# A change to a kernel

A Trainium2 kernel in raw Bass. Each change is traced through the code before it is run; then its result is given, and at the end why.

## The inputs

From the reference program:

~~~python
kernel_name = 'mk_decoder_postln_d1_seqx_r4_2cb7d6'
~~~

The reference program's inputs, by name, type and shape:

~~~text
x: float32 [2, 512, 512]
ctx_2048: float32 [2, 1024, 512]
L0_attn_wq_codes: float32 [512, 2048]
L0_attn_wq_scales: float32 [16, 2048]
L0_attn_bq: float32 [2048]
L0_attn_wk_codes: float32 [512, 2048]
L0_attn_wk_scales: float32 [16, 2048]
L0_attn_bk: float32 [2048]
L0_attn_wv_codes: float32 [512, 2048]
L0_attn_wv_scales: float32 [16, 2048]
L0_attn_bv: float32 [2048]
L0_attn_wo_codes: float32 [2048, 512]
L0_attn_wo_scales: float32 [64, 512]
L0_attn_bo: float32 [512]
L0_xattn_W_qkv: float32 [1536, 512]
L0_xattn_W_o: float32 [512, 512]
L0_xattn_beta_q: float32 []
L0_xattn_beta_k: float32 []
L0_xattn_gate: float32 []
L0_xattn_log_tau: float32 []
L0_ffn_w_gate_up: float32 [4096, 512]
L0_ffn_w_down: float32 [512, 2048]
~~~

## The kernel

This version passes the check below. Parts that the changes do not touch are left out, as marked.

~~~python
from contextlib import ExitStack
import concourse.bass as bass
from concourse import mybir
F32 = mybir.dt.float32
F32R = mybir.dt.float32r
BF16 = mybir.dt.bfloat16
I32 = mybir.dt.int32
ALU = mybir.AluOpType
ACT = mybir.ActivationFunctionType
AX = mybir.AxisListType.X
NB, S, D = 2, 512, 512
NH, HD = 16, 128
SC = float(HD) ** -0.5
NK = 1024
TOPK = 54
NM = 16
EPS = 1e-5
class Queue:
    def __init__(self, sem):
        self.sem = sem
        self.items = []
        self.n = 0
    def add(self, fn, waits, inc):
        if inc:
            self.n += 1
        self.items.append((waits, fn, inc))
        return (self.sem, self.n)
    def emit(self, eng):
        reached = {}
        for waits, fn, inc in self.items:
            for sem, v in waits:
                if reached.get(id(sem), 0) < v:
                    reached[id(sem)] = v
                    eng.wait_ge(sem, v)
            if fn is None:
                continue
            ins = fn(eng)
            if inc:
                ins.then_inc(self.sem, 1)
def flat(ws):
    out = []
    for w in ws:
        if w is None:
            continue
        if isinstance(w, list):
            out += flat(w)
        else:
            out.append(w)
    return out
def decoder_layer(nc, xT, xn, wq, sq, wk, sk, wv, sv, wo, so, bqk, bv, bo,
                  xwq, xwo, ctxT, ctxn, scal, wg, wu, wd, out):
    with ExitStack() as top:
        def sem(name):
            return top.enter_context(nc.semaphore(name))
        pe, act, dve, pool = (Queue(sem(n)) for n in ("s_pe", "s_act", "s_dve", "s_pool"))
        sp = Queue(None)
        def op(q, fn, *waits):
            return q.add(fn, flat(waits), True)
        class Slot:
            def __init__(self, name):
                self.sem = sem(name)
                self.n = 0
            def load(self, dst, src, *waits):
                self.n += 1
                s = self.sem
                sp.add(lambda e: e.dma_start(dst, src).then_inc(s, 16), flat(waits), False)
                return (s, 16 * self.n)
        def mm(outp, pairs, *waits, start=True, stop=True, count=True, at={}):
            ws = flat(waits)
            k = len(pairs)
            for i, (a, b) in enumerate(pairs):
                st, sp_ = start and i == 0, stop and i == k - 1
                last = count and i == k - 1
                def f(e, a=a, b=b, st=st, sp_=sp_):
                    return e.matmul(outp, a, b, start=st, stop=sp_)
                tok = pe.add(f, (ws if i == 0 else []) + flat(at.get(i, [])), last)
            return tok
        regs = {}
        def mm_if(outp, pairs, extra, reg, flag, t_flag, *waits, at={}):
            pe.add(lambda e: e.load(regs[reg], flag), flat([t_flag]), False) if t_flag else None
            mm(outp, pairs[:-1], *waits, stop=False, count=False, at=at)
            def f(e):
                with e.If_ne(regs[reg], 0):
                    for a, b in extra:
                        e.matmul(outp, a, b, start=False, stop=False)
            pe.add(f, [], False)
            return mm(outp, pairs[-1:], at.get(len(pairs) - 1), start=False)
        def two(ah, al, bh):
            return [(al, bh), (ah, bh)]
        def three(ah, al, bh, bl):
            return [(al, bh), (ah, bh), (ah, bl)]
        P = [top.enter_context(nc.psum_tensor(f"p{i}", [128, 512], F32)) for i in range(8)]
        def sbt(ctx, name, shape, dt=F32):
            return ctx.enter_context(nc.sbuf_tensor(name, shape, dt))
        acc = sbt(top, "acc", [128, 8, 512])
        ident = sbt(top, "ident", [128, 128])
        bqk_t = sbt(top, "bqk_t", [128, 32])
        bv_t = sbt(top, "bv_t", [128, 16])
        nms = sbt(top, "nms", [128, 4])
        rs = sbt(top, "rs", [128, 4])
        ri = sbt(top, "ri", [128, 4])
        dm = sbt(top, "dm", [128, 1])
        eps_t = sbt(top, "eps_t", [128, 1])
        sc_t = sbt(top, "sc_t", [128, 4])
        cf = sbt(top, "cf", [128, 8])
        st6 = sbt(top, "st6", [128, 8, 6])
        mv = sbt(top, "mv", [128, 8, 2])
        sd = sbt(top, "sd", [128, 8])
        rstd = sbt(top, "rstd", [128, 8])
        m8 = sbt(top, "m8", [128, 2, 8])
        nmx = sbt(top, "nmx", [128, 8])
        ones = sbt(top, "ones", [128, 1])
        mag = sbt(top, "mag", [128, 48])
        fsum = sbt(top, "fsum", [1, 12, 4])
        flag = sbt(top, "flag", [1, 12])
        JA = sbt(top, "JA", [128, 512], BF16)
        rsx = sbt(top, "rsx", [128, 8])
        rix = sbt(top, "rix", [128, 8])
        t_id0 = op(pool, lambda e: e.memset(ident[:, :], 0.0))
        t_id = op(pool, lambda e: e.affine_select(
            out=ident[:, :], in_=ident[:, :], compare_op=ALU.not_equal, fill=1.0, base=0,
            pattern=[[-1, 128]], channel_multiplier=1), t_id0)
        t_one = op(pool, lambda e: e.memset(ones[:, :], 1.0))
        t_eps = op(pool, lambda e: e.memset(eps_t[:, :], EPS))
        R1 = sbt(top, "R1", [128, 3 * 4096], F32R)
        WV = sbt(top, "WV", [128, 2, 4, 512], F32R)
        V = sbt(top, "V", [128, 2, 2, 4, 512], F32R)
        XT = R1[:, 0:8192].rearrange("p (b x k c) -> p b x k c", b=2, x=2, k=4)
        WQK = R1[:, 8192:12288].rearrange("p (s w x k c) -> p s w x k c", s=2, w=2, x=2, k=4)
        RAW = sbt(top, "RAW", [128, 4, 512])
        SCL = sbt(top, "SCL", [128, 4, 512])
        SX0 = sbt(top, "SX0", [128, 1024])
        ph1 = ExitStack()
        QK = sbt(ph1, "QK", [128, 2, 2, 2, 512], F32R)
        PT = sbt(ph1, "PT", [128, 2, 4, 512], F32R)
        OT = sbt(ph1, "OT", [128, 4, 2, 512], F32R)
        WO = sbt(ph1, "WO", [128, 2, 2, 2, 512], F32R)
        PR = sbt(ph1, "PR", [128, 3, 512])
        BO = sbt(ph1, "BO", [128, 512])
        JK = sbt(ph1, "JK", [128, 512], BF16)
# ... lines 141 to 143 left out
        SX = sbt(ph2, "SX", [128, 7, 1024])
        SG = sbt(ph2, "SG", [128, 2, 512])
        CN = sbt(ph2, "CN", [128, 2, 2, 512], F32R)
        ph2.close()
        raw_s = [Slot(f"s_raw{i}") for i in range(4)]
        scl_s = [Slot(f"s_scl{i}") for i in range(4)]
        misc_s = Slot("s_misc")
        acc_s = [Slot(f"s_acc{b}") for b in range(2)]
        x_s = [Slot(f"s_x{i}") for i in range(8)]
        bo_s = Slot("s_bo")
        raw_free = [None] * 4
        npiece = [0]
        W = {}
        pend = []
        NJ = 32
        HB = [(2 * p + i, b) for p in range(6) for b in range(2) for i in range(2)]
        HB += [(12 + i, b) for b in range(2) for i in range(4)]
        WJ = []
        for j, (h, b) in enumerate(HB):
            WJ.append(WJ[j - 2] if j >= 2 and HB[j - 2][0] == h else j)
        AVEND = {(h // 4, b): j for j, (h, b) in enumerate(HB)}
        now = [0]
        checks, sums = [], []
        FL = {}
        def check_lo(key, lo, tl):
            checks.append((now[0], key, lo, tl))
        def run_checks(every=False):
            while checks and (every or checks[0][0] < now[0]):
                _, key, lo, tl = checks.pop(0)
                first, n, col, ts = FL.setdefault(key, (4 * len(FL), 4 if key[0] == "v" else 2, len(FL), []))
                m = mag[:, first + len(ts):first + len(ts) + 1]
                T[("JA",)] = op(act, lambda e, lo=lo, m=m: e.activation(JA[:, :], lo, ACT.Abs, accum_out=m),
                                tl, T.get(("JA",)))
                ts.append(T[("JA",)])
                if len(ts) == n:
                    sums.append((now[0], key))
        def run_sums():
            while sums and sums[0][0] < now[0]:
                _, key = sums.pop(0)
                first, n, col, ts = FL[key]
                k, ps = fbank()
                o = ps[0:1, 0:n]
                t = pe.add(lambda e, o=o, first=first, n=n: e.matmul(o, ones[:, 0:1], mag[:, first:first + n],
                                                                  start=True, stop=True),
                           flat([ts, t_one, bank[5 + k]]), True)
                t = op(act, lambda e, o=o, col=col, n=n: e.activation(fsum[:, col, 0:n], o, ACT.Copy,
                                                                       accum_out=flag[:, col:col + 1]), t)
                bank[5 + k] = t
                T[("flag", *key)] = t
        def flag_of(key):
            c = FL[key][2]
            return flag[0:1, c:c + 1].bitcast(I32), T[("flag", *key)]
        def piece_a(key, hi, lo, src, ssrc, sview, free, em, el):
            n = npiece[0]
            npiece[0] += 1
            k = n % 4
            td = raw_s[k].load(RAW[:, k, :], src, raw_free[k])
            ts = scl_s[k].load(SCL[:, k, 0:sview], ssrc, raw_free[k])
            raw = RAW[:, k, :]
            if sview == 128:
                rv = raw.rearrange("p (a c) -> p a c", a=4)
                sv_ = SCL[:, k, 0:128].unsqueeze(1).to_broadcast((128, 4, 128))
            else:
                rv, sv_ = raw, SCL[:, k, :]
            tm = op(em, lambda e: e.tensor_tensor(rv, rv, sv_, ALU.mult), td, ts)
            th = op(act, lambda e: e.activation(hi, raw, ACT.Copy), tm, free)
            def b():
                tl = op(el, lambda e: e.tensor_tensor(lo, raw, hi, ALU.subtract), th, free)
                raw_free[k] = tl
                W.setdefault(key, []).extend([th, tl])
                if key[0] != "qk":
                    check_lo(key, lo, tl)
            pend.append(b)
        def flush():
            while pend:
                pend.pop(0)()
        def prep_qk(j, w, em=None, el=None):
            h, s = HB[j][0], j % 2
            src, ss = ((wq, sq), (wk, sk))[w]
            hi = WQK[:, s, w, 0].rearrange("p a c -> p (a c)")
            lo = WQK[:, s, w, 1].rearrange("p a c -> p (a c)")
            piece_a(("qk", j, w), hi, lo, src[h], bc8(ss, h), 128, T.get(("proj", j - 2, w)),
                    em or pool, el or pool)
        def bc8(ss, h):
            return ss[:, h * 128:(h + 1) * 128].unsqueeze(1).to_broadcast((16, 8, 128))
        def prep_v(g, kt, em=None, el=None):
            ssrc = sv[:, g * 512:(g + 1) * 512].unsqueeze(1).to_broadcast((16, 8, 512))
            piece_a(("v", g), WV[:, 0, kt], WV[:, 1, kt], wv[g, kt], ssrc, 512,
                    T.get(("vproj", g - 1, 1)), em or pool, el or dve)
        def prep_o(h):
            s, i = (h // 2) % 2, h % 2
            ssrc = so[4 * h:4 * h + 4, :].unsqueeze(1).to_broadcast((4, 32, 512))
            piece_a(("o", h // 2), WO[:, s, i, 0], WO[:, s, i, 1], wo[h], ssrc, 512,
                    T.get(("woproj", h // 2 - 2, 1)), pool, pool)
        T = {}
        bank = [None] * 8
        nf = [0]
        def fbank():
            k = nf[0] % 3
            nf[0] += 1
            return k, P[5 + k][:, :]
        evac = []
        def proj_qk(j, w):
            b, s = HB[j][1], j % 2
            k, ps = fbank()
            pairs = []
            for kt in range(4):
                pairs += three(WQK[:, s, w, 0, kt], WQK[:, s, w, 1, kt], XT[:, b, 0, kt], XT[:, b, 1, kt])
            xt = T[("xt", b)]
            t = mm(ps, pairs, W[("qk", WJ[j], w)], bank[5 + k], at={3 * a: xt[2 * a:2 * a + 2] for a in range(4)})
            evac_qk(j, w, k, ps, t)
        def proj_first():
            (kq, pq), (kk, pk) = fbank(), fbank()
            for kt in range(4):
                xt = T[("xt", 0)][2 * kt:2 * kt + 2]
                tk = []
                for w, ps in ((0, pq), (1, pk)):
                    tk.append(mm(ps, three(WQK[:, 0, w, 0, kt], WQK[:, 0, w, 1, kt], XT[:, 0, 0, kt], XT[:, 0, 1, kt]),
                                 W[("qk", 0, w)], xt, start=kt == 0, stop=kt == 3))
            evac_qk(0, 0, kq, pq, tk[0])
            evac_qk(0, 1, kk, pk, tk[1])
        def evac_qk(j, w, k, ps, t):
            h, s = HB[j][0], j % 2
            T[("proj", j, w)] = t
            bias = bqk_t[:, w * 16 + h:w * 16 + h + 1]
            hi, lo = QK[:, s, w, 0], QK[:, s, w, 1]
            free = T.get(("S", 4 * (j - 2) + 3))
            th = op(act, lambda e: e.activation(hi, ps, ACT.Identity, bias=bias), t, free, T_BIAS)
            def lo_():
                tl = op(dve, lambda e: e.scalar_tensor_tensor(
                    out=lo, in0=ps, scalar=bias, in1=hi, op0=ALU.add, op1=ALU.subtract), th, free, T_BIAS)
                bank[5 + k] = [th, tl]
                T[("qk", j, w)] = [th, tl]
            evac.append(lo_)
        def proj_v(G, b, tt):
            k, ps = fbank()
            pairs, extra = [], []
            for kt in range(4):
                c = slice(tt * 128, (tt + 1) * 128)
                xh, xl = XT[:, b, 0, kt, c], XT[:, b, 1, kt, c]
                pairs += two(xh, xl, WV[:, 0, kt])
                extra.append((xh, WV[:, 1, kt]))
            wv_ = W[("v", G)]
            if G == b == 0:
                t = mm(ps, pairs + extra, T[("xt", b)], bank[5 + k],
                       at={**{2 * a: [wv_[2 * a]] for a in range(4)}, **{8 + a: [wv_[2 * a + 1]] for a in range(4)}})
            else:
                f, t_f = flag_of(("v", G))
                t = mm_if(ps, pairs, extra, "v", f, None if tt else t_f, T[("xt", b)], wv_, bank[5 + k])
            if tt == 3:
                T[("vproj", G, b)] = t
            hi, lo = V[:, b, 0, tt], V[:, b, 1, tt]
            free = T[("AV", AVEND[G - 1, b])] if G else None
            th = op(act, lambda e: e.activation(hi, ps, ACT.Copy), t, free)
            def lo_():
                tl = op(dve, lambda e: e.tensor_tensor(lo, ps, hi, ALU.subtract), th, free)
                bank[5 + k] = [th, tl]
                T.setdefault(("v", G, b), []).extend([th, tl])
            evac.append(lo_)
        def proj_o(q, tt):
# ... lines 304 to 307 left out
            for i in range(2):
                j = 2 * q + i
                c = slice(tt * 128, (tt + 1) * 128)
                pairs += two(OT[:, j % 4, 0, c], OT[:, j % 4, 1, c], WO[:, p % 2, i, 0])
                extra.append((OT[:, j % 4, 0, c], WO[:, p % 2, i, 1]))
            f, t_f = flag_of(("o", p))
            t = mm_if(ps, pairs, extra, "o", f, None if tt else t_f, W[("o", p)], T[("ot", 2 * q)], T[("ot", 2 * q + 1)],
                      bank[5 + k])
            if tt == 3:
                T[("woproj", p, b)] = T[("otfree", q)] = t
            a = acc[:, b * 4 + tt]
            def add_():
                r = b * 4 + tt
                ta = op(dve, lambda e: e.tensor_tensor(a, ps, a, ALU.add), t, T[("acc", r)])
                bank[5 + k] = ta
                T[("acc", r)] = ta
            evac.append(add_)
        def scores(i):
            j, qt = divmod(i, 4)
            s = j % 2
            c = slice(qt * 128, (qt + 1) * 128)
            ps = P[i % 2][:, :]
            T[("S", i)] = mm(ps, three(QK[:, s, 0, 0, c], QK[:, s, 0, 1, c], QK[:, s, 1, 0], QK[:, s, 1, 1]),
                             T[("qk", j, 0)], T[("qk", j, 1)], T.get(("exp", i - 2)))
            m = nms[:, i % 4:i % 4 + 1]
            tm = op(dve, lambda e: e.tensor_scalar(JK[:, :], ps, -SC, None, ALU.mult, ALU.min, accum_out=m),
                    T[("S", i)], T.get(("max", i - 1)), T.get(("exp", i - 4)))
            T[("max", i)] = tm
        def softexp(i):
            ps = P[i % 2][:, :]
            m = nms[:, i % 4:i % 4 + 1]
            T[("exp", i)] = op(act, lambda e: e.activation(
                PR[:, i % 3, :], ps, ACT.Exp, bias=m, scale=SC, accum_out=rs[:, i % 4:i % 4 + 1]),
                T[("max", i)], T.get(("T", i - 3)), T.get(("rec", i - 4)))
        def recip(i):
            T[("rec", i)] = op(dve, lambda e: e.reciprocal(ri[:, i % 4:i % 4 + 1], rs[:, i % 4:i % 4 + 1]),
                               T[("exp", i)], T.get(("norm", i - 4)))
        def norm(i):
            p = PR[:, i % 3, :]
            T[("norm", i)] = op(dve, lambda e: e.tensor_scalar(p, p, ri[:, i % 4:i % 4 + 1], None, ALU.mult),
                                T[("rec", i)])
        def transp(i):
            j, qt = divmod(i, 4)
            tp = P[2 + i % 2][:, :]
            free = T.get(("Tev", i - 2))
            for kt in range(4):
                c = slice(kt * 128, (kt + 1) * 128)
                t = pe.add(lambda e, c=c: e.transpose(tp[:, c], PR[:, i % 3, c], ident[:, :]),
                           flat([T[("norm", i)], free, t_id]) if kt == 0 else [], kt == 3)
            T[("T", i)] = t
            c = slice(qt * 128, (qt + 1) * 128)
            tv = tp.rearrange("p (a c) -> p a c", a=4)
            hi, lo = PT[:, 0, :, c], PT[:, 1, :, c]
            fr = T.get(("AV", j - 1))
            th = op(act, lambda e: e.activation(hi, tv, ACT.Copy), t, fr)
            def lo_():
                tl = op(dve, lambda e: e.tensor_tensor(lo, tv, hi, ALU.subtract), th, fr)
                T[("Tev", i)] = [th, tl]
            evac.append(lo_)
        def av(j):
# ... lines 368 to 377 left out
            hi, lo = OT[:, j % 4, 0], OT[:, j % 4, 1]
            fr = T.get(("otfree", j // 2 - 2))
            th = op(act, lambda e: e.activation(hi, ps, ACT.Identity, bias=bias), t, fr, T_BIAS)
            def lo_():
                tl = op(dve, lambda e: e.scalar_tensor_tensor(
                    out=lo, in0=ps, scalar=bias, in1=hi, op0=ALU.add, op1=ALU.subtract), th, fr, T_BIAS)
                T[("ot", j)] = [th, tl]
            evac.append(lo_)
        def evacs():
            while evac:
                evac.pop(0)()
        t_x = {}
        def load_x(b, kt):
            t_x[b, kt] = x_s[4 * b + kt].load(acc[:, 4 * b + kt], xT[b][:, kt * 512:(kt + 1) * 512])
        def split_x(b, kt):
            raw, hi, lo = acc[:, 4 * b + kt], XT[:, b, 0, kt], XT[:, b, 1, kt]
            td = t_x[b, kt]
            th = op(act, lambda e: e.activation(hi, raw, ACT.Copy), td)
            tl = op(dve, lambda e: e.tensor_tensor(lo, raw, hi, ALU.subtract), th)
            T.setdefault(("xt", b), []).extend([th, tl])
        def load_acc(b):
            t_acc[b] = acc_s[b].load(acc[:, 4 * b:4 * b + 4, :], xn[:, 4 * b:4 * b + 4, :], T[("xt", b)])
        t_acc = [None, None]
        def ln_stats(rows):
            ts = [op(dve, lambda e, r=r: e.bn_stats(st6[:, r, :], acc[:, r]), T[("acc", r)]) for r in rows]
            for r, t in zip(rows, ts):
                T[("mv", r)] = op(dve, lambda e, r=r: e.bn_aggr(mv[:, r, :], st6[:, r, :]), t)
        def ln_rstd(r0, n):
            t = op(act, lambda e: e.activation(sd[:, r0:r0 + n], mv[:, r0:r0 + n, 1], ACT.Sqrt, bias=eps_t[:, 0:1]),
                   [T[("mv", r)] for r in range(r0, r0 + n)], t_eps)
            t = op(dve, lambda e: e.reciprocal(rstd[:, r0:r0 + n], sd[:, r0:r0 + n]), t)
            for r in range(r0, r0 + n):
                T[("rstd", r)] = t
        def ln_apply(r):
            a = acc[:, r]
            T[("acc", r)] = op(dve, lambda e: e.tensor_scalar(
                a, a, mv[:, r, 0:1], rstd[:, r:r + 1], ALU.subtract, ALU.mult), T[("rstd", r)])
        def act_table(f):
            op(act, lambda e: e.activation(dm[:, 0:1], eps_t[:, 0:1], f), t_eps, T.get(("dm",)))
            T[("dm",)] = (act.sem, act.n)
        stage = {"n": 0, "free": [None, None]}
        def staged(ps, hi, lo, t, free, four=False):
            s = stage["n"] % 2
            stage["n"] += 1
            buf = SG[:, s, :]
            if four:
                buf = buf.rearrange("p (a c) -> p a c", a=4)
            tc = op(act, lambda e: e.activation(buf, ps, ACT.Copy), t, stage["free"][s], free, T[("otfree", 15)])
            th = op(act, lambda e: e.activation(hi, ps, ACT.Copy), t, free)
            tl = op(pool, lambda e: e.tensor_tensor(lo, buf, hi, ALU.subtract), tc, th, free)
            stage["free"][s] = tl
            return [tc, th], [th, tl]
        def direct(ps, hi, lo, t, free):
            th = op(act, lambda e: e.activation(hi, ps, ACT.Copy), t, free)
            tl = op(dve, lambda e: e.tensor_tensor(lo, ps, hi, ALU.subtract), th, free)
            return [th, tl], [th, tl]
        def to_T(r, dst, k, into, evac_, free=None):
            tp = P[k][:, :]
            for kt in range(4):
# ... lines 437 to 446 left out
            T.setdefault(into, []).extend(done)
        def conv(hi, lo, src, free):
            k = npiece[0] % 4
            npiece[0] += 1
            td = raw_s[k].load(RAW[:, k, :], src, raw_free[k])
            raw = RAW[:, k, :]
            th = op(act, lambda e: e.activation(hi, raw, ACT.Copy), td, free)
            tl = op(pool, lambda e: e.tensor_tensor(lo, raw, hi, ALU.subtract), th, free)
            raw_free[k] = tl
            return [th, tl]
        XW = WV
        QX = V
        X2T = R1[:, 0:4096].rearrange("p (x k c) -> p x k c", x=2, k=4)
        OX = X2T
        CT0 = R1[:, 4096:12288].rearrange("p (k x c) -> p k x c", k=4, x=2)
        PX = R1[:, 4096:12288].rearrange("p (x k c) -> p x k c", x=2, k=8)
        CT1 = C1[:, :].rearrange("p (k x c) -> p k x c", k=4, x=2)
        CT = (CT0, CT1)
        WD = C1[:, 0:3072].rearrange("p (s x c) -> p s x c", s=3, x=2)
        HH = C1[:, 3072:5120].rearrange("p (s x c) -> p s x c", s=2, x=2)
        CN2 = C1[:, 5120:8192].rearrange("p (s x c) -> p s x c", s=3, x=2)
        WF = V[:, 0].rearrange("p x k c -> p (x k c)").rearrange("p (s x c) -> p s x c", s=4, x=2)
        X3 = (V[:, 1], R1[:, 4096:8192].rearrange("p (x k c) -> p x k c", x=2, k=4))
        HF = SX0[:, :].rearrange("p (s c) -> p s c", s=2)
        SCLW = SCL[:, :, :].rearrange("p (s a) c -> p s (a c)", s=2)
        WX = (SCLW[:, 0, :], SX[:, 0, :])
        def load_xw(src, kt, free):
            T.setdefault(("xw", src), []).extend(
                conv(XW[:, 0, kt], XW[:, 1, kt], (xwq, xwo)[src][:, kt], free))
        def load_ct(b, n, free):
            kt, c = n // 2, slice((n % 2) * 512, (n % 2 + 1) * 512)
            T.setdefault(("ct", b), []).extend(conv(CT[b][:, kt, 0, c], CT[b][:, kt, 1, c], ctxT[b][:, kt, c], free))
# ... lines 479 to 492 left out
        def sx(n):
            return (SX0[:, :], SCLW[:, 1, :])[n] if n < 2 else SX[:, n - 1, :]
# ... lines 495 to 548 left out
        def run(k):
            for _ in range(k):
                next(gen, None)
        def until(n):
            while ("rix", n) not in T:
                next(gen, None)
# ... lines 555 to 570 left out
        def cn(s, x):
            return CN[:, s, x] if s < 2 else CN2[:, s - 2, x]
        def load_cn():
            n = cn_n[0]
            if n == 32:
                return
            cn_n[0] += 1
            b, kt, s = n // 16, n % 8, n % 5
            free = T.get(("cnuse", n - 5))
            if n < 2:
                free = [T[("TE", 127)], T[("bo",)]]
            elif n < 5:
                free = T[("xsl", 1)]
            T[("cn", n)] = conv(cn(s, 0), cn(s, 1), ctxn[b, kt], free)
        def avx(n, ms, banks, q):
            b, kt, s = n // 16, n % 8, n % 5
            px = [T[("ptx", 4 * b + i)] for i in range(q.start // 128, q.stop // 128)]
            for m, k in zip(ms, banks):
                c = slice(m * 128, (m + 1) * 128)
                t = mm(P[k][:, q], three(cn(s, 0)[:, c], cn(s, 1)[:, c], PX[:, 0, kt, q], PX[:, 1, kt, q]),
                       T[("cn", n)], px, bank[k] if kt == 0 and q.start == 0 else None, start=kt == 0, stop=kt == 7)
                T[("avm", m)] = t
            T[("cnuse", n)] = t
        def ox(b, ms, banks, q):
            for m, k in zip(ms, banks):
                bk, T[("ox", b, m, q.start)] = direct(P[k][:, q], OX[:, 0, m, q], OX[:, 1, m, q], T[("avm", m)], None)
                bank[k] = bk
# ... lines 598 to 608 left out
            bank[k] = T[("acc", r)] = op(dve, lambda e: e.scalar_tensor_tensor(
                out=a, in0=ps, scalar=rix[:, r:r + 1], in1=a, op0=ALU.mult, op1=ALU.add), t, T[("acc", r)], T[("rix", r)])
        def ln2(b, half, steps=0):
            r = 4 * b + 2 * half
            ln_stats([r, r + 1])
            run(steps)
            ln_rstd(r, 2)
            ln_apply(r)
            ln_apply(r + 1)
        def x3t(b, tt, k):
            to_T(4 * b + tt, X3[b], k, ("x3", b, tt // 2), "direct", T[("xsl", 1)])
        def load_gu(n):
            if n < 2 * NM:
                m, s = n % NM, n % 2
                free = T[("gu", n - 2)] if n > 1 else T[("xsl", 0)]
                T[("wf", n)] = [conv(WF[:, 2 * s + i, 0], WF[:, 2 * s + i, 1], src, free)
                                for i, src in enumerate((wg[m], wu[m]))]
        def load_wd(n):
            if n < 2 * NM:
                free = T[("down", n - 3)] if n > 2 else T[("xsl", 1)]
                T[("wd", n)] = conv(WD[:, n % 3, 0], WD[:, n % 3, 1], wd[n % NM], free)
        def gu(n, banks, halves=(0, 1)):
            b, s = n // NM, n % 2
            c = slice(halves[0] * 256, halves[-1] * 256 + 256)
            for i in range(2):
                k = banks[i]
                pairs = []
                for kt in range(4):
                    d = slice(kt * 128, (kt + 1) * 128)
                    pairs += three(WF[:, 2 * s + i, 0, d], WF[:, 2 * s + i, 1, d], X3[b][:, 0, kt, c], X3[b][:, 1, kt, c])
                T[("g", n, i)] = mm(P[k][:, c], pairs, T[("wf", n)][i], [T[("x3", b, h)] for h in halves],
                                    bank[k] if halves[0] == 0 else None)
            T[("gu", n)] = T[("g", n, 1)]
        def act_gu(n, banks):
            s = n % 2
            kg, ku = banks
            g, u = P[kg][:, :], P[ku][:, :]
            hf, hi, lo = HF[:, s, :], HH[:, s, 0, :], HH[:, s, 1, :]
            fr = [T.get(("down", n - 2)), T[("xsl", 1)]]
            t = op(act, lambda e: e.activation(hf, g, ACT.Silu), T[("g", n, 0)], T.get(("hl", n - 2)), T[("TX", 1)])
            bank[kg] = t
            t = op(dve, lambda e: e.tensor_tensor(hf, u, hf, ALU.mult), T[("g", n, 1)], t)
            bank[ku] = t
            a = op(act, lambda e: e.activation(hi, hf, ACT.Copy), t, fr)
            T[("hl", n)] = [a, op(dve, lambda e: e.tensor_tensor(lo, hf, hi, ALU.subtract), a, fr)]
        def down(n):
            m, s = n % NM, n % 2
            for tt in range(4):
                c = slice(tt * 128, (tt + 1) * 128)
                t = mm(P[tt][:, :], three(HH[:, s, 0, c], HH[:, s, 1, c], WD[:, n % 3, 0], WD[:, n % 3, 1]),
                       T[("hl", n)], T[("wd", n)], bank[tt] if m == 0 else None, start=m == 0, stop=m == NM - 1)
                T[("dn", tt)] = t
            T[("down", n)] = t
        out_s = Slot("s_out")
        def ffn_end(b):
            act_table(ACT.Sqrt)
            for tt in range(4):
                r = 4 * b + tt
                a, ps = acc[:, r], P[tt][:, :]
                bank[tt] = T[("acc", r)] = op(dve, lambda e, a=a, ps=ps: e.tensor_tensor(a, ps, a, ALU.add),
                                              T[("dn", tt)], T[("acc", r)])
            ln_stats(range(4 * b, 4 * b + 4))
            ln_rstd(4 * b, 4)
            for r in range(4 * b, 4 * b + 4):
                ln_apply(r)
                T[("out",)] = out_s.load(out[r], acc[:, r], T[("acc", r)])
        prep_qk(0, 0, dve, dve)
        load_x(0, 0)
        prep_qk(0, 1, dve, dve)
        for kt in range(1, 4):
            load_x(0, kt)
        flush()
        for kt in range(4):
            split_x(0, kt)
        t_b = misc_s.load(bqk_t[:, :], bqk)
        t_b = misc_s.load(bv_t[:, :], bv)
        T_BIAS = misc_s.load(sc_t[:, :], scal)
        prep_v(0, 0, pool, dve)
        prep_v(0, 1, pool, dve)
        proj_first()
        evacs()
        scores(0)
        scores(1)
        softexp(0)
        softexp(1)
        flush()
        prep_v(0, 2, pool, dve)
        prep_v(0, 3, dve, dve)
        flush()
        for kt in range(4):
            load_x(1, kt)
        recip(0)
        norm(0)
        prep_qk(1, 0)
        prep_qk(1, 1)
        for tt in range(4):
            proj_v(0, 0, tt)
            evacs()
        flush()
        t_bo = bo_s.load(BO[:, :], bo.to_broadcast((128, 512)))
        def add_bo(r):
            T[("acc", r)] = T[("bo",)] = op(pool, lambda e: e.tensor_tensor(acc[:, r], acc[:, r], BO[:, :], ALU.add),
                                            t_acc[r // 4], t_bo)
        g_, lt, bq_, bk_ = (sc_t[:, i:i + 1] for i in range(4))
        t = op(act, lambda e: e.activation(cf[:, 0:1], g_, ACT.Exp, scale=-1.0), T_BIAS)
        t2 = op(act, lambda e: e.activation(cf[:, 1:2], lt, ACT.Exp))
        t = op(dve, lambda e: e.tensor_scalar(cf[:, 2:3], cf[:, 0:1], 1.0, None, ALU.add), t)
        t = op(dve, lambda e: e.reciprocal(cf[:, 3:4], cf[:, 2:3]), t)
        ta = op(dve, lambda e: e.tensor_scalar(cf[:, 4:5], cf[:, 3:4], -1.0, 1.0, ALU.mult, ALU.add), t)
        tb = op(dve, lambda e: e.tensor_scalar(cf[:, 5:6], cf[:, 3:4], bq_, None, ALU.mult), t)
        t = op(dve, lambda e: e.scalar_tensor_tensor(out=cf[:, 6:7], in0=cf[:, 4:5], scalar=bk_,
                                                     in1=cf[:, 5:6], op0=ALU.mult, op1=ALU.add), ta, tb)
        T_CF = op(dve, lambda e: e.tensor_scalar(cf[:, 7:8], cf[:, 6:7], cf[:, 1:2], float(D) ** -0.5,
                                                 ALU.mult, ALU.mult), t, t2)
        for i in range(4 * NJ):
            j, qt = divmod(i, 4)
            now[0] = i
            if i + 1 < 4 * NJ:
                recip(i + 1)
            if qt < 2 and j + 1 < NJ:
                proj_qk(j + 1, qt)
            if i + 1 < 4 * NJ:
# ... lines 731 to 737 left out
            if qt >= 2:
                u = j % 8
                if u < 2 and j >= 8:
                    proj_v(j // 8, 1, 2 * u + qt - 2)
                elif 1 <= j <= 2:
                    proj_v(0, 1, 2 * j + qt - 4)
                elif u >= 6 and j < 24:
                    proj_v(j // 8 + 1, 0, 2 * (u - 6) + qt - 2)
            if qt < 3:
                transp(i)
            if i + 2 < 4 * NJ:
                scores(i + 2)
            run_sums()
            evacs()
            if i + 2 < 4 * NJ:
                softexp(i + 2)
            run_checks()
            todo = []
            if j % 8 in (4, 5) and qt < 2 and j < 24:
                todo.append(lambda: prep_v(j // 8 + 1, 2 * (j % 8 - 4) + qt))
            if qt < 2 and j + 2 < NJ and WJ[j + 2] == j + 2:
                todo.append(lambda: prep_qk(j + 2, qt))
            if qt >= 2 and (j % 4 == 0 and j < 28 or j == 26):
                todo.append(lambda: prep_o((j // 2 if j < 24 else j - 12) + qt - 2))
            if not todo:
                flush()
            for f in todo:
                f()
                while len(pend) > 1:
                    pend.pop(0)()
            if j == 0 and qt < 2:
                split_x(1, 2 * qt)
                split_x(1, 2 * qt + 1)
            if j == 0 and qt == 3:
                load_acc(0)
                load_acc(1)
            if j in (1, 3):
                add_bo(2 * (j - 1) + qt)
            if j in (28, 29) and qt >= 2:
                load_xw(0, 2 * (j - 28) + qt - 2, T[("vproj", 3, 1)])
            if (j, qt) == (29, 0):
# ... lines 779 to 796 left out
            if i == 125:
                T_SCL = list(raw_free)
# ... lines 799 to 812 left out
        ALL, LEFT, RIGHT = slice(0, 512), slice(0, 256), slice(256, 512)
# ... lines 814 to 819 left out
        bank[4] = T[("ot", NJ - 1)]
# ... lines 821 to 866 left out
        for kt in range(4):
# ... lines 868 to 877 left out
        for kt in range(8):
# ... lines 879 to 902 left out
        for kt in range(8):
# ... lines 904 to 930 left out
        def tx_pair(n):
            until(n)
            for hf in range(2):
                tx(n, hf, 6 + hf)
        def avx1(part, kts):
            ms = (2 * part, 2 * part + 1)
            for kt in kts:
                avx(16 + 8 * part + kt, ms, (6, 7), ALL)
                load_cn()
                run(1)
            if kts[-1] == 7:
                ox(1, ms, (6, 7), ALL)
        def x3_pair(half):
            x3t(1, 2 * half, 6)
            x3t(1, 2 * half + 1, 7)
        def wo_pair(half):
            w_o(1, 2 * half, 6)
            w_o(1, 2 * half + 1, 7)
            ln2(1, half)
        before = {7: lambda: tx_pair(5), 12: lambda: tx_pair(7), 14: lambda: wo_pair(0), 15: lambda: x3_pair(0)}
        after = {6: lambda: tx_pair(4), 11: lambda: tx_pair(6), 12: lambda: avx1(0, range(8)),
                 13: lambda: avx1(1, range(8)), 14: lambda: wo_pair(1), 15: lambda: x3_pair(1)}
        for n in range(2, 2 * NM + 1):
            if n in before:
                before[n]()
            if n < 2 * NM:
                banks = (4, 5) if n % 2 or 6 <= n < NM else (6, 7)
                gu(n, banks)
                act_gu(n, banks)
# ... lines 960 to 967 left out
            if n % NM == 0:
                ffn_end(n // NM - 1)
        sp.add(None, [T[("out",)]], False)
        block = top.enter_context(nc.Block())
        @block.sync
        def _(e):
            sp.emit(e)
        @block.tensor
        def _(e):
            regs.update((n, e.alloc_register("lo_" + n)) for n in ("v", "o"))
            pe.emit(e)
        @block.vector
        def _(e):
            dve.emit(e)
        @block.scalar
        def _(e):
            act.emit(e)
        @block.gpsimd
        def _(e):
            pool.emit(e)
def kernel(**inputs):
    import numpy as np
    import concourse.bacc as bacc
    from concourse import mybir as mb
    from concourse.bass_utils import run_bass_kernel_spmd
    a = {k: np.asarray(v) for k, v in inputs.items()}
    def qk(w):
        return w.reshape(16, 4, 8, 16, 128).transpose(3, 0, 2, 1, 4).reshape(16, 128, 512)
    def rows(w):
        return w.reshape(4, 128, -1).transpose(1, 0, 2)
    x, ctx = a["x"], a["ctx_2048"]
    gu = a["L0_ffn_w_gate_up"]
    def inner(w):
        return w.reshape(16, 128, 4, 128).transpose(0, 3, 2, 1).reshape(16, 128, 512)
    arrays = {
        "xT": x.reshape(2, 512, 16, 4, 8).transpose(0, 2, 4, 3, 1).reshape(2, 128, 2048),
        "xn": x.reshape(8, 128, 512).transpose(1, 0, 2),
        "wq": qk(a["L0_attn_wq_codes"]), "sq": a["L0_attn_wq_scales"],
        "wk": qk(a["L0_attn_wk_codes"]), "sk": a["L0_attn_wk_scales"],
        "wv": a["L0_attn_wv_codes"].reshape(16, 4, 8, 4, 512).transpose(3, 1, 0, 2, 4).reshape(4, 4, 128, 512),
        "sv": a["L0_attn_wv_scales"],
        "wo": a["L0_attn_wo_codes"].reshape(16, 128, 512), "so": a["L0_attn_wo_scales"],
        "bqk": np.concatenate([a["L0_attn_bq"].reshape(16, 128).T, a["L0_attn_bk"].reshape(16, 128).T], axis=1),
        "bv": a["L0_attn_bv"].reshape(16, 128).T,
        "bo": a["L0_attn_bo"].reshape(1, 512),
        "xwq": rows(a["L0_xattn_W_qkv"][:512].T), "xwo": rows(a["L0_xattn_W_o"].T),
        "ctxT": ctx.reshape(2, 1024, 4, 128).transpose(0, 3, 2, 1), "ctxn": ctx.reshape(2, 8, 128, 512),
        "scal": np.broadcast_to(np.stack([a["L0_xattn_gate"], a["L0_xattn_log_tau"], a["L0_xattn_beta_q"],
                                          a["L0_xattn_beta_k"]]).reshape(1, 4), (128, 4)),
        "wg": inner(gu[:2048]), "wu": inner(gu[2048:]),
        "wd": a["L0_ffn_w_down"].T.reshape(16, 128, 512),
    }
    nc = bacc.Bacc("TRN2", target_bir_lowering=False, num_devices=1)
    sent, args = {}, {}
    for name, v in arrays.items():
        v = np.ascontiguousarray(v)
        sent["in_" + name] = v
        args[name] = nc.dram_tensor("in_" + name, v.shape, mb.dt.from_np(v.dtype), kind="ExternalInput").ap()
    args["out"] = nc.dram_tensor("out_x", (8, 128, 512), mb.dt.float32, kind="ExternalOutput").ap()
    decoder_layer(nc, **args)
    r = run_bass_kernel_spmd(nc, [sent], core_ids=[0])
    return r.results[0]["out_x"].reshape(2, 512, 512)
~~~

## The check

Each version is built for the chip and then run in the instruction-level simulator with its race detector on. The run must end, and the outputs must be finite and agree with the reference within bounds. A version can fail by a data race, a semaphore race, a deadlock, NaN or inf, wrong values, a read of memory that it has not written, or a refusal by the build. The simulator fills memory that was never written with NaN and refuses most reads of bytes that still belong to an earlier tile.

## Change 1, to the kernel above

~~~diff
--- before.py
+++ after.py
@@ -48,7 +48,7 @@
             out.append(w)
     return out
 def decoder_layer(nc, xT, xn, wq, sq, wk, sk, wv, sv, wo, so, bqk, bv, bo,
-                  xwq, xwo, ctxT, ctxn, scal, wg, wu, wd, out):
+                  xwq, xwo, ctxT, ctxn, scal, wg, wu, wd, rq, rk, out):
     with ExitStack() as top:
         def sem(name):
             return top.enter_context(nc.semaphore(name))
@@ -110,9 +110,11 @@
         m8 = sbt(top, "m8", [128, 2, 8])
         nmx = sbt(top, "nmx", [128, 8])
         ones = sbt(top, "ones", [128, 1])
-        mag = sbt(top, "mag", [128, 48])
-        fsum = sbt(top, "fsum", [1, 12, 4])
-        flag = sbt(top, "flag", [1, 12])
+        mag = sbt(top, "mag", [128, 8, 4])
+        fsum = sbt(top, "fsum", [1, 4])
+        flag = sbt(top, "flag", [1, 32])
+        bqs = sbt(top, "bqs", [128, 32])
+        ssc = sbt(top, "ssc", [128, 2])
         JA = sbt(top, "JA", [128, 512], BF16)
         rsx = sbt(top, "rsx", [128, 8])
         rix = sbt(top, "rix", [128, 8])
@@ -151,6 +153,7 @@
         acc_s = [Slot(f"s_acc{b}") for b in range(2)]
         x_s = [Slot(f"s_x{i}") for i in range(8)]
         bo_s = Slot("s_bo")
+        scr_s = [Slot(f"s_scr{w}") for w in range(2)]
         raw_free = [None] * 4
         npiece = [0]
         W = {}
@@ -170,35 +173,35 @@
         def run_checks(every=False):
             while checks and (every or checks[0][0] < now[0]):
                 _, key, lo, tl = checks.pop(0)
-                first, n, col, ts = FL.setdefault(key, (4 * len(FL), 4 if key[0] == "v" else 2, len(FL), []))
-                m = mag[:, first + len(ts):first + len(ts) + 1]
+                n, col, ts = FL.setdefault(key, (4 if key[0] == "v" else 2, len(FL), []))
+                m = mag[:, col % 8, len(ts):len(ts) + 1]
                 T[("JA",)] = op(act, lambda e, lo=lo, m=m: e.activation(JA[:, :], lo, ACT.Abs, accum_out=m),
-                                tl, T.get(("JA",)))
+                                tl, T.get(("JA",)), T.get(("flag", col - 8)))
                 ts.append(T[("JA",)])
                 if len(ts) == n:
                     sums.append((now[0], key))
         def run_sums():
             while sums and sums[0][0] < now[0]:
                 _, key = sums.pop(0)
-                first, n, col, ts = FL[key]
+                n, col, ts = FL[key]
                 k, ps = fbank()
                 o = ps[0:1, 0:n]
-                t = pe.add(lambda e, o=o, first=first, n=n: e.matmul(o, ones[:, 0:1], mag[:, first:first + n],
-                                                                  start=True, stop=True),
+                t = pe.add(lambda e, o=o, col=col, n=n: e.matmul(o, ones[:, 0:1], mag[:, col % 8, 0:n],
+                                                                 start=True, stop=True),
                            flat([ts, t_one, bank[5 + k]]), True)
-                t = op(act, lambda e, o=o, col=col, n=n: e.activation(fsum[:, col, 0:n], o, ACT.Copy,
-                                                                       accum_out=flag[:, col:col + 1]), t)
-                bank[5 + k] = t
-                T[("flag", *key)] = t
+                t = op(act, lambda e, o=o, col=col, n=n: e.activation(fsum[:, 0:n], o, ACT.Copy,
+                                                                       accum_out=flag[:, col:col + 1]),
+                       t, T.get(("flag", col - 1)))
+                bank[5 + k] = T[("flag", col)] = t
         def flag_of(key):
-            c = FL[key][2]
-            return flag[0:1, c:c + 1].bitcast(I32), T[("flag", *key)]
-        def piece_a(key, hi, lo, src, ssrc, sview, free, em, el):
+            c = FL[key][1]
+            return flag[0:1, c:c + 1].bitcast(I32), T[("flag", c)]
+        def piece_a(key, hi, lo, src, ssrc, sview, free, em, el, ready=None):
             n = npiece[0]
             npiece[0] += 1
             k = n % 4
             td = raw_s[k].load(RAW[:, k, :], src, raw_free[k])
-            ts = scl_s[k].load(SCL[:, k, 0:sview], ssrc, raw_free[k])
+            ts = scl_s[k].load(SCL[:, k, 0:sview], ssrc, raw_free[k], ready)
             raw = RAW[:, k, :]
             if sview == 128:
                 rv = raw.rearrange("p (a c) -> p a c", a=4)
@@ -211,19 +214,19 @@
                 tl = op(el, lambda e: e.tensor_tensor(lo, raw, hi, ALU.subtract), th, free)
                 raw_free[k] = tl
                 W.setdefault(key, []).extend([th, tl])
-                if key[0] != "qk":
-                    check_lo(key, lo, tl)
+                if key[:2] != ("qk", 0):
+                    check_lo(key[:2], lo, tl)
             pend.append(b)
         def flush():
             while pend:
                 pend.pop(0)()
         def prep_qk(j, w, em=None, el=None):
             h, s = HB[j][0], j % 2
-            src, ss = ((wq, sq), (wk, sk))[w]
+            src, ss = ((wq, rq if h else sq), (wk, rk if h else sk))[w]
             hi = WQK[:, s, w, 0].rearrange("p a c -> p (a c)")
             lo = WQK[:, s, w, 1].rearrange("p a c -> p (a c)")
             piece_a(("qk", j, w), hi, lo, src[h], bc8(ss, h), 128, T.get(("proj", j - 2, w)),
-                    em or pool, el or pool)
+                    em or pool, el or pool, T[("scr", w)] if h else None)
         def bc8(ss, h):
             return ss[:, h * 128:(h + 1) * 128].unsqueeze(1).to_broadcast((16, 8, 128))
         def prep_v(g, kt, em=None, el=None):
@@ -246,11 +249,16 @@
         def proj_qk(j, w):
             b, s = HB[j][1], j % 2
             k, ps = fbank()
-            pairs = []
+            pairs, extra = [], []
             for kt in range(4):
-                pairs += three(WQK[:, s, w, 0, kt], WQK[:, s, w, 1, kt], XT[:, b, 0, kt], XT[:, b, 1, kt])
-            xt = T[("xt", b)]
-            t = mm(ps, pairs, W[("qk", WJ[j], w)], bank[5 + k], at={3 * a: xt[2 * a:2 * a + 2] for a in range(4)})
+                wh, wl, xh, xl = WQK[:, s, w, 0, kt], WQK[:, s, w, 1, kt], XT[:, b, 0, kt], XT[:, b, 1, kt]
+                pairs += [(wh, xh), (wh, xl)]
+                extra.append((wl, xh))
+            if j < 2 or HB[j][0] == 0:
+                t = mm(ps, pairs + extra, W[("qk", WJ[j], w)], T[("xt", b)], bank[5 + k])
+            else:
+                f, t_f = flag_of(("qk", WJ[j]))
+                t = mm_if(ps, pairs, extra, "qk", f, None if w else t_f, W[("qk", WJ[j], w)], T[("xt", b)], bank[5 + k])
             evac_qk(j, w, k, ps, t)
         def proj_first():
             (kq, pq), (kk, pk) = fbank(), fbank()
@@ -265,10 +273,10 @@
         def evac_qk(j, w, k, ps, t):
             h, s = HB[j][0], j % 2
             T[("proj", j, w)] = t
-            bias = bqk_t[:, w * 16 + h:w * 16 + h + 1]
+            bias = (bqs if h else bqk_t)[:, w * 16 + h:w * 16 + h + 1]
             hi, lo = QK[:, s, w, 0], QK[:, s, w, 1]
             free = T.get(("S", 4 * (j - 2) + 3))
-            th = op(act, lambda e: e.activation(hi, ps, ACT.Identity, bias=bias), t, free, T_BIAS)
+            th = op(act, lambda e: e.activation(hi, ps, ACT.Identity, bias=bias), t, free, T_BIAS, T.get(("bqs",)) if h else None)
             def lo_():
                 tl = op(dve, lambda e: e.scalar_tensor_tensor(
                     out=lo, in0=ps, scalar=bias, in1=hi, op0=ALU.add, op1=ALU.subtract), th, free, T_BIAS)
@@ -330,14 +338,16 @@
             T[("S", i)] = mm(ps, three(QK[:, s, 0, 0, c], QK[:, s, 0, 1, c], QK[:, s, 1, 0], QK[:, s, 1, 1]),
                              T[("qk", j, 0)], T[("qk", j, 1)], T.get(("exp", i - 2)))
             m = nms[:, i % 4:i % 4 + 1]
-            tm = op(dve, lambda e: e.tensor_scalar(JK[:, :], ps, -SC, None, ALU.mult, ALU.min, accum_out=m),
+            nsc = ssc[:, 1:2] if HB[j][0] else -SC
+            tm = op(dve, lambda e: e.tensor_scalar(JK[:, :], ps, nsc, None, ALU.mult, ALU.min, accum_out=m),
                     T[("S", i)], T.get(("max", i - 1)), T.get(("exp", i - 4)))
             T[("max", i)] = tm
         def softexp(i):
             ps = P[i % 2][:, :]
+            sc = ssc[:, 0:1] if HB[i // 4][0] else SC
             m = nms[:, i % 4:i % 4 + 1]
             T[("exp", i)] = op(act, lambda e: e.activation(
-                PR[:, i % 3, :], ps, ACT.Exp, bias=m, scale=SC, accum_out=rs[:, i % 4:i % 4 + 1]),
+                PR[:, i % 3, :], ps, ACT.Exp, bias=m, scale=sc, accum_out=rs[:, i % 4:i % 4 + 1]),
                 T[("max", i)], T.get(("T", i - 3)), T.get(("rec", i - 4)))
         def recip(i):
             T[("rec", i)] = op(dve, lambda e: e.reciprocal(ri[:, i % 4:i % 4 + 1], rs[:, i % 4:i % 4 + 1]),
@@ -396,7 +406,8 @@
             tl = op(dve, lambda e: e.tensor_tensor(lo, raw, hi, ALU.subtract), th)
             T.setdefault(("xt", b), []).extend([th, tl])
         def load_acc(b):
-            t_acc[b] = acc_s[b].load(acc[:, 4 * b:4 * b + 4, :], xn[:, 4 * b:4 * b + 4, :], T[("xt", b)])
+            t_acc[b] = acc_s[b].load(acc[:, 4 * b:4 * b + 4, :], xn[:, 4 * b:4 * b + 4, :], T[("xt", b)],
+                                    T[("scr", 0)], T[("scr", 1)], T[("bqs",)], T[("ssc",)])
         t_acc = [None, None]
         def ln_stats(rows):
             ts = [op(dve, lambda e, r=r: e.bn_stats(st6[:, r, :], acc[:, r]), T[("acc", r)]) for r in rows]
@@ -672,6 +683,50 @@
             for r in range(4 * b, 4 * b + 4):
                 ln_apply(r)
                 T[("out",)] = out_s.load(out[r], acc[:, r], T[("acc", r)])
+        sr = acc[:, 0].rearrange("p (w c) -> p w c", w=2)
+        sx_ = acc[:, 1].rearrange("p (w c) -> p w c", w=2)
+        tiny = acc[:, 2, 0:64].rearrange("p (n c) -> p n c", c=2)
+        tinyi = acc[:, 2, 0:64].bitcast(I32).rearrange("p (n c) -> p n c", c=2)
+        ref, dif, neq, cm, tmp, cc, rc = (tiny[:, i] for i in range(7))
+        refi, cmi, mski, k1 = tinyi[:, 0], tinyi[:, 3], tinyi[:, 7], tinyi[:, 8, 0:1]
+        t_k1 = op(pool, lambda e: e.memset(k1, 0x7FFFFF))
+        def factor_load():
+            t = None
+            for w, ss in enumerate((sq, sk)):
+                misc_s.load(sr[:, w], ss.rearrange("a (b c) -> (a b) c", c=256))
+                t = misc_s.load(ref[:, w:w + 1], ss[0:1, 0:1].to_broadcast((128, 1)))
+            return t
+        def factor(t_s):
+            td = []
+            for w in range(2):
+                a, x = sr[:, w].bitcast(I32), sx_[:, w].bitcast(I32)
+                t = op(dve, lambda e, a=a, x=x, w=w: e.tensor_tensor(
+                    x, a, refi[:, w:w + 1].to_broadcast((128, 256)), ALU.bitwise_xor), t_s)
+                t = op(dve, lambda e, x=x: e.tensor_tensor(x, x, k1.to_broadcast((128, 256)), ALU.bitwise_and), t, t_k1)
+                td.append(op(dve, lambda e, x=x, w=w: e.tensor_reduce(dif[:, w:w + 1], x, AX, ALU.max), t))
+            k, ps = fbank()
+            t = pe.add(lambda e: e.matmul(ps[:, 0:2], ones[:, 0:1].to_broadcast((128, 128)), dif, start=True, stop=True),
+                       flat([td, t_one, bank[5 + k]]), True)
+            tn = op(dve, lambda e: e.tensor_scalar(neq, ps[:, 0:2], 0.0, None, ALU.is_gt), t)
+            bank[5 + k] = tn
+            t = op(dve, lambda e: e.tensor_scalar(mski, neq, 8388607.0, -8388608.0, ALU.mult, ALU.add), tn)
+            for w in range(2):
+                a = sr[:, w].bitcast(I32)
+                tm = op(dve, lambda e, a=a, w=w: e.tensor_tensor(
+                    a, a, mski[:, w:w + 1].to_broadcast((128, 256)), ALU.bitwise_and), t)
+                T[("scr", w)] = scr_s[w].load((rq, rk)[w].rearrange("a (b c) -> (a b) c", c=256), sr[:, w], tm)
+            t = op(dve, lambda e: e.tensor_tensor(cmi, refi, k1.to_broadcast((128, 2)), ALU.bitwise_and), t_s, t_k1)
+            one_i = ones[:, 0:1].bitcast(I32).to_broadcast((128, 2))
+            t = op(dve, lambda e: e.tensor_tensor(cmi, cmi, one_i, ALU.bitwise_or), t, t_one)
+            t1 = op(dve, lambda e: e.tensor_scalar(tmp, cm, -1.0, 1.0, ALU.mult, ALU.add), t)
+            t1 = op(dve, lambda e: e.tensor_tensor(tmp, tmp, neq, ALU.mult), t1, tn)
+            tc = op(dve, lambda e: e.tensor_tensor(cc, tmp, cm, ALU.add), t1)
+            tr = op(dve, lambda e: e.reciprocal(rc, cc), tc)
+            for w in range(2):
+                T[("bqs",)] = op(dve, lambda e, w=w: e.tensor_scalar(
+                    bqs[:, w * 16:w * 16 + 16], bqk_t[:, w * 16:w * 16 + 16], rc[:, w:w + 1], None, ALU.mult), tr, T_BIAS)
+            t = op(dve, lambda e: e.tensor_scalar(ssc[:, 0:1], cc[:, 0:1], cc[:, 1:2], SC, ALU.mult, ALU.mult), tc)
+            T[("ssc",)] = op(dve, lambda e: e.tensor_scalar(ssc[:, 1:2], ssc[:, 0:1], -1.0, None, ALU.mult), t)
         prep_qk(0, 0, dve, dve)
         load_x(0, 0)
         prep_qk(0, 1, dve, dve)
@@ -695,8 +750,10 @@
         prep_v(0, 2, pool, dve)
         prep_v(0, 3, dve, dve)
         flush()
+        t_s = factor_load()
         for kt in range(4):
             load_x(1, kt)
+        factor(t_s)
         recip(0)
         norm(0)
         prep_qk(1, 0)
@@ -755,8 +812,8 @@
             todo = []
             if j % 8 in (4, 5) and qt < 2 and j < 24:
                 todo.append(lambda: prep_v(j // 8 + 1, 2 * (j % 8 - 4) + qt))
-            if qt < 2 and j + 2 < NJ and WJ[j + 2] == j + 2:
-                todo.append(lambda: prep_qk(j + 2, qt))
+            if qt >= 2 and j + 3 < NJ and WJ[j + 3] == j + 3:
+                todo.append(lambda: prep_qk(j + 3, qt - 2))
             if qt >= 2 and (j % 4 == 0 and j < 28 or j == 26):
                 todo.append(lambda: prep_o((j // 2 if j < 24 else j - 12) + qt - 2))
             if not todo:
@@ -974,7 +1031,7 @@
             sp.emit(e)
         @block.tensor
         def _(e):
-            regs.update((n, e.alloc_register("lo_" + n)) for n in ("v", "o"))
+            regs.update((n, e.alloc_register("lo_" + n)) for n in ("qk", "v", "o"))
             pe.emit(e)
         @block.vector
         def _(e):
@@ -1023,6 +1080,8 @@
         v = np.ascontiguousarray(v)
         sent["in_" + name] = v
         args[name] = nc.dram_tensor("in_" + name, v.shape, mb.dt.from_np(v.dtype), kind="ExternalInput").ap()
+    for name in ("rq", "rk"):
+        args[name] = nc.dram_tensor(name, (16, 2048), mb.dt.float32, kind="Internal").ap()
     args["out"] = nc.dram_tensor("out_x", (8, 128, 512), mb.dt.float32, kind="ExternalOutput").ap()
     decoder_layer(nc, **args)
     r = run_bass_kernel_spmd(nc, [sent], core_ids=[0])
~~~

### Trace

1. Hunks in order.
- Signature gains `rq, rk`, internal DRAM tensors (16, 2048).
- `mag` becomes [128, 8, 4], `fsum` [1, 4], `flag` [1, 32]; `bqs` [128, 32] and `ssc` [128, 2] are new.
- `scr_s`, two new DMA semaphores.
- `run_checks`, `run_sums`, `flag_of`: row `col % 8`, tokens under `("flag", col)`.
- `piece_a` gains `ready`; lo checks now cover qk pieces with j > 0; `prep_qk` reads `rq`/`rk` for h > 0.
- `proj_qk` uses `mm_if` for h > 0; `evac_qk` takes bias from `bqs`; `scores` and `softexp` take scale from `ssc`.
- `load_acc` gains four waits.
- `factor_load` and `factor` use `acc[:, 0]`, `acc[:, 1]` and 64 columns of `acc[:, 2]`, one bank from `fbank`, and `misc_s`.
- Startup calls `factor_load()` and `factor(t_s)`; `prep_qk` in the loop moves to `j + 3`, `qt >= 2`; a "qk" register; DRAM tensors for `rq`, `rk`.

2. The flag ring. For `col` 8, `m = mag[:, 0, ...]` waits `T.get(("flag", 0))`, the ACT copy issued after the ones-matmul that reads row 0. That copy waits for the matmul, so overwriting row 0 is ordered. Columns: 4 v groups, 8 o pairs, and qk keys for j with a new head. Of 32 j values, 16 have a new head; j = 0 and 1 need care. `HB` begins (0,0), (1,0), (0,1), (1,1), so `WJ[1] = 1`, key ("qk", 1) is checked, j = 0 is excluded. That gives 15 qk keys, 27 columns in total, inside 32. The shared `fsum` is ordered through `("flag", col - 1)`. Closed.

3. Flag for j = 1: `if j < 2 or HB[j][0] == 0` takes the full product, so no flag is needed there. For j = 3, `flag_of(("qk", 1))` is first read near i = 8 (j = 2, qt = 0). The pieces of j = 1 are flushed before the loop, or at startup's `flush()`, and checked with `now` 0, run at i = 1, summed at i = 2 or later. The flag is made well before i = 8. Closed.

4. Arithmetic of the factor. `mski` is 1·8388607 − 8388608 = −1 when mantissas differ and −8388608 = 0xFF800000 when they agree, so the mask keeps everything or sign and exponent. `cc` is 1 or the common mantissa accordingly, `bqs` carries the bias divided by it, and `ssc` multiplies both factors back with `SC`. The Vector engine page of the Trainium skill says integers are exact only below 2^24; the XOR results are masked to 23 bits, so `tensor_reduce` max is exact. The values would hold if the inputs to it were intact.

5. Who owns `acc[:, 2]` at startup? `tinyi` is `acc[:, 2, 0:64]` as [32, 2] pairs, and `k1 = tinyi[:, 8, 0:1]` is element 16 of row 2. It is written by `t_k1 = op(pool, lambda e: e.memset(k1, 0x7FFFFF))`, with no waits. That op follows only the early ident/ones/eps ops on the pool queue.
Next comes `load_x(0, kt)` for kt 0 to 3: `x_s[4 * b + kt].load(acc[:, 4 * b + kt], xT[b][:, kt * 512:(kt + 1) * 512])`. For kt = 2 the destination is `acc[:, 2]`, all 512 columns, element 16 included, again with no waits.

6. Does anything order these two writes? SP items before that load are the RAW and SCL loads of pieces 0 and 1, whose `raw_free` is None, and `load_x(0, 0)`, `load_x(0, 1)`. SP has therefore executed no `wait_ge` at all when it issues `load_x(0, 2)`. The pool has none on the x semaphores. So the memset and the DMA write the same 4 bytes of each of 128 partitions with no order either way. This is a data race from the first instructions.

7. Consequence under each order. If the memset lands first, the DMA replaces k1 with a word of x, and `factor` ANDs with that. If it lands second, `split_x(0, 2)`, which reads `raw = acc[:, 2]`, takes a corrupted x element. Neither order gives the intended program.

8. The same row region in `factor_load`: `misc_s.load(sr[:, w], ...)` writes `acc[:, 0]`, and `ref` writes into `acc[:, 2]`, both with no waits. Could SP be held back by earlier items? `prep_v(0, 2)` and `prep_v(0, 3)` are pieces 4 and 5, slots 0 and 1, waiting on `raw_free[0]` and `raw_free[1]`. Those are the subtracts of pieces 0 and 1, issued on DVE by the `flush()` ahead of the `split_x` loop. So SP may issue the scale loads while ACT or DVE still reads `acc[:, 0]` in `split_x(0, 0)`. A second unordered pair.

9. `misc_s` counts. Three startup loads give 16, 32, 48, and `T_BIAS` is (s, 48). `factor_load` adds four more on the same semaphore, to 112. SP does not wait for 48 before issuing them, as step 8 shows. The DMA page of the Trainium skill states that two in-flight DMAs sharing a semaphore can satisfy an earlier threshold early. ACT's wait at 48 in `evac_qk(0, 0)` can then be met by other increments: a semaphore race too, but met later than step 6, because the four loads follow several waits on SP.

10. Remaining places. `sx_` on `acc[:, 1]` is written by DVE XOR, against ACT's `split_x(0, 1)` read of that row. DVE's own `split_x(0, 1)` subtract waits `th` and precedes it, so that pair is ordered. `load_acc` waits `scr`, `bqs` and `ssc`, so the later overwrite is covered. `softexp` reading `ssc` waits on `("max", i)`, a later DVE count. The DRAM reload of `rq` waits `scr_s`, at 16. The scale reads close.

11. Ranking. The unordered k1 memset and `load_x(0, 2)` exist on every schedule and are met at the very start; the `acc[:, 0]` reuse is a further data race; the `misc_s` threshold is a semaphore race met later; wrong values would follow from k1 anyway. The forecast is a data race first.

Verdict before the run: it fails with a data race (chance of passing: 3 in 100).

### Result

The version failed with a data race.

~~~text
RaceCondition: Single-core race (core 0)
WRITE(acc) without proper synchronization with prior op WRITE(acc) which is Pool instruction #10, but this WRITE is only synchronized with Pool instructions through #4. The current op is SDMA packets on HWDGE queue of SP (qSPDynamicHW) engines 0,1,2,3,4,5,6,7,8,9,10,11,12,13,14,15 (#6 on engine 0).
Prior Instruction I-11144 :  PL Memset out=[dt.int32@acc_set+1040:[[4096, 128], [1, 1]]] mode=Const constant=8388607  update:S[s_pool]++1
Current Instruction I-58 :  SP DMACopy out=[dt.float32@acc_set+1024:[[4096, 128], [1, 512]]] in=[dt.float32@in_xT_set+1024:[[2048, 128], [1, 512]]] queue=qSPDynamicHW mode=Copy oob_is_err=True cce_op=AluOpType.bypass single_packet=False ant_dge_precooked=True  update:S[s_x2]+=16
~~~

## Trying a fix

Steps 5 and 6 found it: instruction #10 on Pool is the `k1` memset; offset 1040 is 16 bytes into row 2, which starts at 1024 and which `load_x(0, 2)`, signalled by `s_x2`, fills. Steps 8 and 9 name the companion slips in `factor_load`, mended here too.

~~~diff
--- before.py
+++ after.py
@@ -690,12 +690,12 @@
         ref, dif, neq, cm, tmp, cc, rc = (tiny[:, i] for i in range(7))
         refi, cmi, mski, k1 = tinyi[:, 0], tinyi[:, 3], tinyi[:, 7], tinyi[:, 8, 0:1]
-        t_k1 = op(pool, lambda e: e.memset(k1, 0x7FFFFF))
         def factor_load():
             t = None
             for w, ss in enumerate((sq, sk)):
-                misc_s.load(sr[:, w], ss.rearrange("a (b c) -> (a b) c", c=256))
+                misc_s.load(sr[:, w], ss.rearrange("a (b c) -> (a b) c", c=256), T[("xt", 0)], T_BIAS)
                 t = misc_s.load(ref[:, w:w + 1], ss[0:1, 0:1].to_broadcast((128, 1)))
             return t
         def factor(t_s):
+            t_k1 = op(pool, lambda e: e.memset(k1, 0x7FFFFF), T[("xt", 0)])
             td = []
             for w in range(2):
~~~

All scratch writes to rows 0 to 2 now follow the last `split_x(0, kt)` readers, and the four new increments of `misc_s` follow the 48 that `T_BIAS` counts. The new waits look only to work queued earlier, so no cycle appears. Risk remains from the new qk flags: step 2 undercounts them, since 19 qk keys make 31 columns, still inside 32. Bank rotation against left-out lines is the main doubt. Chance of passing: 77 in 100.

The patched version passed the check.

The run shows that the three edits together close the race and that the check finds no second fault; no edit was tested alone, and the patched version was not run on a chip. The patch cures the fault. It orders a little more than the scratch needs: SP's `load_x(1, kt)` loads now queue behind all of `T[("xt", 0)]`, row 3 included. "16 bytes into row 2" is false: the offsets count elements, so `k1` lies 64 bytes in.

## Why change 1 failed

The deciding rule comes from the code and the message: no wait orders Pool's memset and SP's DMA in either direction. The Trainium skill's architecture page calls engines independent and unsynced access to one memory a real hazard. Before the change, the startup loads were the first writers of these rows, and `load_acc` refilled them only after the splits.

A chip could be harmed too: if x lands last, `k1` holds x's bits and the mantissa masks are wrong; not run.

The trace in hindsight. Steps 5 and 6 decided it, with the right cause and the very pair the message names.

Step 1's "`proj_qk` uses `mm_if` for h > 0" is false for `j` = 1, which has head 1 and takes the full product, as step 3 says.

Step 2 is false: "Of 32 j values, 16 have a new head", "15 qk keys, 27 columns". `WJ[j] == j` holds for 12 of the first 24 and all of the last 8, so 20; less j = 0 gives 19, and 19 + 4 + 8 = 31, still inside 32. Its reason for `fsum` is incomplete as well: the o pair prepared at j = 4 is summed before v group 1, which holds the column before it, so `T.get(("flag", col - 1))` is None there, and the order comes from the ones-matmul's wait on `ts`.

Step 7's "Neither order gives the intended program" is too strong: a memset landing after both `split_x(0, 2)` reads and before `factor` would work, and that is the order the patched version imposes. Step 11's "wrong values would follow from k1 anyway" is too strong for the same reason.

The faults of steps 8 and 9 are absent from the patched version: the scale loads wait for the splits, and their increments of `misc_s` come after the 48 that `T_BIAS` counts, which is safe. The failing run stopped before showing either.

To carry over. When new scratch is laid over a buffer that other code fills and reads, check that each scratch write, a constant's memset included, is ordered against that fill and its readers, and that the next fill of the buffer is ordered after the scratch's last use.
